# A change to a kernel

A Trainium2 kernel in raw Bass. Each change is traced through the code before it is run; then its result is given, and at the end why.

## The inputs

From the reference program:

~~~python
kernel_name = 'mk_prb_d1_jaxref_r8_616b84'
~~~

The reference program's inputs, by name, type and shape:

~~~text
L0_attn_x: float32 [4, 512, 128]
L0_attn_w_qkv: float32 [384, 128]
L0_attn_w_proj: float32 [128, 128]
L0_attn_b_proj: float32 [128]
L0_attn_rel_bias_table: float32 [32, 16]
L0_ffn_q_nw: float32 [255, 128]
L0_ffn_q_nb: float32 [255]
L0_ffn_q_w1: float32 [256, 128, 16]
L0_ffn_q_b1: float32 [256, 16]
L0_ffn_q_w2: float32 [256, 16, 128]
L0_ffn_q_b2: float32 [256, 128]
L0_ffn_k_nw: float32 [255, 128]
L0_ffn_k_nb: float32 [255]
L0_ffn_k_w1: float32 [256, 128, 16]
L0_ffn_k_b1: float32 [256, 16]
L0_ffn_k_w2: float32 [256, 16, 128]
L0_ffn_k_b2: float32 [256, 128]
L0_ffn_v_nw: float32 [255, 128]
L0_ffn_v_nb: float32 [255]
L0_ffn_v_w1: float32 [256, 128, 16]
L0_ffn_v_b1: float32 [256, 16]
L0_ffn_v_w2: float32 [256, 16, 128]
L0_ffn_v_b2: float32 [256, 128]
L0_ffn_f_nw: float32 [255, 128]
L0_ffn_f_nb: float32 [255]
L0_ffn_f_w1: float32 [256, 128, 16]
L0_ffn_f_b1: float32 [256, 16]
L0_ffn_f_w2: float32 [256, 16, 128]
L0_ffn_f_b2: float32 [256, 128]
~~~

## The kernel

This version passes the check below. Parts that the changes do not touch are left out, as marked.

~~~python
from contextlib import ExitStack
import concourse.bass as bass
from concourse import mybir
F32 = mybir.dt.float32
F32R = mybir.dt.float32r
BF16 = mybir.dt.bfloat16
I32 = mybir.dt.int32
ALU = mybir.AluOpType
ACT = mybir.ActivationFunctionType
X = mybir.AxisListType.X
P = 128
NB, NS = 4, 512
KT = NS // P
NT = NB * KT
H, D = 16, 8
HG = 4
HR = P // HG
NG = H // HG
BUCKETS = 32
SAT = 92
WIN = P + 2 * SAT
STRIP = 2 * NS - P
LEAVES, LW, NODES = 256, 16, 256
LB = P // LW
BLK = LEAVES // LB
TILES = NT + BLK
GT = 4
LOGIT_BANKS = ((2, 3), (4, 5))
PATH_BANKS = (6, 7)
CELL = LEAVES // 8 + 1
CHUNKS = 4
GROUPS = TILES // GT
NTREE = 3
TF = 3
ROW = P + 1
WROW = 2 * P + 1
U = HG * KT
LAG = 4
SLOTS = U + LAG
EARLY = 2
WEIGH_AT = 6
EPS_LN, EPS_SD = 1e-5, 1e-5
LOWEST = -3.0e38
C_ID, C_LQ, C_LK, C_HEAD, C_ONE, C_LEAF, C_B8, C_T, C_REV, C_N = 0, 128, 129, 130, 134, 138, 139, 171, 172, 300
CREDIT = {"ks": 1, "km": 1, "max": 2, "acc": 1, "osb": 1, "pv": 8, "p2": 17, "ot": 1, "pr": 1, "at": 1, "ex": 2,
          "yl": 1, "hr": 1, "hh": 1, "hm": 1, "mk": 1, "yy": 1, "st": 16}
STEPS = NB * NG
STAGE_AT = {"x": 0, "h": 2, "m": 3, "y": 5}
EVERY = 4
TREES_FROM, QK_FROM, ATT_FROM, ROUTE_FROM, F_FROM = -16, 131, 139, 174, 226
ATT_PE, ATT_DVE, ATT_ACT = {"s": 0, "p": 2, "o": 3}, {"s": 0, "o": 3}, {"s": 1, "p": 2}
def slot_of(n, at):
    return n * SLOTS + at
def stages(slot_):
    found = []
    for what, d in STAGE_AT.items():
        for first, start, count in ((0, TREES_FROM, NTREE * GROUPS), (NTREE * GROUPS, F_FROM, GROUPS)):
            k, rest = divmod(slot_ - start - d, EVERY)
            if rest == 0 and 0 <= k < count:
                found.append((what, first + k))
    return found
def qk_at(slot_):
    t = slot_ - QK_FROM
    return [t] if 0 <= t < 2 * NB else []
def attend(delays, slot_):
    return [(k, i) for i in range(NT) for k, d in reversed(delays.items()) if ATT_FROM + 2 * i + d == slot_]
def window(kt):
    return max(0, P * kt - SAT), min(NS, P * kt + P + SAT)
def backward(a):
    (step, n), (one, cols) = a.ap
    return bass.AP(tensor=a.tensor, offset=a.offset + one * (cols - 1), ap=[[step, n], [-one, cols]])
def build(nc, x, wq, wk, wv, wp, bp, table, onehot, cf, cb, nw, nb, wl, b2, out):
    bias_hi = nc.dram_tensor("bias_hi", [H, 2 * NS], F32).ap()
    bias_lo = nc.dram_tensor("bias_lo", [H, 2 * NS], F32).ap()
    bias_bf = nc.dram_tensor("bias_bf", [H, 2 * NS], BF16).ap()
    xs = [nc.dram_tensor(f"xs{t}", [TILES * P, ROW], F32).ap() for t in range(2)]
    ys = [nc.dram_tensor(f"ys{t}", [TILES * P, P], F32).ap() for t in range(NTREE)]
    ctx = ExitStack()
    with ctx:
        def sb(name, shape, dt=F32):
            return ctx.enter_context(nc.sbuf_tensor(name, shape, dt))
# ... lines 82 to 97 left out
        nbT = sb("nbT", [P, NTREE + 1, 2])
        acc = sb("acc", [P, NT, P])
        wq_s = sb("wq_s", [P, NG, P])
        wk_s = sb("wk_s", [P, NG, P])
# ... lines 102 to 104 left out
        far = sb("far", [P, 2, H])
        cst = sb("cst", [P, C_N])
        rev_r = sb("rev_r", [P, P], F32R)
        cbt = sb("cbt", [P, 2, P], BF16)
# ... lines 109 to 153 left out
        ps = ctx.enter_context(nc.psum_tensor("ps", [P, 8, NS], F32))
        OB, WB = 4, 6
        BB = {"x": 5, "h": 5, "m": 7, "y": 7}
        FB = (BB["x"], BB["m"])
        VB = (2, 3, 4, 5)
        XB = (4, 5, 0, 1)
        PJ = (1, 0)
        bank = lambda i: ps[:, i, :]
        S = {n: ctx.enter_context(nc.semaphore(n)) for n in (
            "d_ew0 d_ew1 d_ew2 d_ew3 d_x d_c d_w d_u d_b d_f d_z d_n d_sc tc pa oh hb pop nbt d_nb z_mx pl tab_in d_far aug lkc mxc "
            "sl tick rt_in rt_out ones ln_m ln_r ln_sub ln_sq ln_out xT_ps xT_sb xnT_sb tab_ps tab_sb v_ps v_sb lg bit oh5 rk rt id wsc "
            "proj p1 mt p2 pv ot at pr h ex osb ats vr qs ks km max qs2 rc norm acc "
            "lx0 lx1 lw0 lw1 st xT xTs hh hr mk hm yy yl d_nf yT_ps yT_sb "
            "g_y g_v0 g_v1 g_v2 g_v3 g_b g_o0 g_o1 g_o2 g_o3 t_ps t_sb s_ps s_mx s_ex pT_ps pT_sb o_ps y_sb y_add dv d_out").split()}
        LX, LW_ = (S["lx0"], S["lx1"]), (S["lw0"], S["lw1"])
        block = ctx.enter_context(nc.Block())
        @block.sync
        def _(sp):
            for n, k in CREDIT.items():
                sp.sem_inc(S[n], k)
            sp.dma_start(acc[:], x.rearrange("b (t p) c -> p (b t) c", p=P)).then_inc(S["d_x"], 16)
            sp.dma_start(cst[:], cf).then_inc(S["d_c"], 16)
            sp.dma_start(cbt[:], cb).then_inc(S["d_c"], 16)
            for i, t in enumerate((xTs, hr)):
# ... lines 178 to 203 left out
            def rows(n):
                t, m = divmod(n, GROUPS)
                sp.dma_start(xl[:, n % 2], xs[t % 2][m * GT * P:(m + 1) * GT * P, :].rearrange("(t p) c -> p t c", p=P)
                             ).then_inc(LX[n % 2], 16)
            def blocks(n):
                return [sp.value_load(ew[0:1, n * GT + k:n * GT + k + 1], min_val=0, max_val=4 * BLK - 1) for k in range(GT)]
            def weights(block_of, par):
                for k, e in enumerate(block_of):
                    sp.dma_start(wt[:, par, k, :], wl[bass.ds(e, 1), :, :].rearrange("a p c -> p (a c)")).then_inc(LW_[par], 16)
# ... lines 213 to 249 left out
            for b in range(NB):
                sp.wait_ge(S["y_add"], b + 1)
                sp.wait_ge(S["acc"], b + 1 + CREDIT["acc"])
                sp.dma_start(out[b].rearrange("(t p) c -> p t c", p=P), acc[:, b * KT:(b + 1) * KT, :]).then_inc(S["d_out"], 16)
            sp.wait_ge(S["d_out"], 16 * NB)
        @block.gpsimd
        def _(pool):
# ... lines 257 to 260 left out
            def settle(ins):
                done[0] += 1
                ins.then_inc(S["pl"], 1)
                pool.wait_ge(S["pl"], done[0])
            G = nc.gpsimd
            def far_rows():
# ... lines 267 to 276 left out
                pool.wait_ge(S["d_c"], 32)
                ident_jr = cst[:, C_ID:C_ID + P].rearrange("p (j r) -> p j r", r=HR)
                settle(G.tensor_tensor(rowm[:], ident_jr[:, 0], ident_jr[:, 1], ALU.add))
                settle(G.tensor_tensor(rowm[:], rowm[:], ident_jr[:, 2], ALU.add))
                settle(G.tensor_tensor(rowm[:], rowm[:], ident_jr[:, 3], ALU.add))
                settle(G.tensor_tensor(lkc[:], cst[:, C_LK:C_LK + 1], rowm[:, 28:29], ALU.subtract))
                settle(G.tensor_tensor(lkc[:], lkc[:], rowm[:, 29:30], ALU.subtract))
                G.tensor_tensor(lkc[:], lkc[:], rowm[:, 30:31], ALU.subtract).then_inc(S["lkc"], 1)
# ... lines 285 to 298 left out
            def tree_edges():
                settle(G.iota(n1, [[P, 2]], base=1, channel_multiplier=1, allow_small_or_imprecise_dtypes=True))
                settle(G.iota(row, [[1, LEAVES]], base=0, channel_multiplier=0, allow_small_or_imprecise_dtypes=True))
                settle(G.memset(wd, float(LEAVES)))
                for lv in range(1, 8):
# ... lines 304 to 325 left out
            def left_rows():
                settle(G.memset(left[:].rearrange("p a b -> p (a b)"), -1.0))
                settle(G.affine_select(left[:], left[:], [[-P, KT], [P, KT - 1]], ALU.is_ge, 0.0,
                                       base=P - SAT - 1, channel_multiplier=-1))
                pool.wait_ge(S["d_z"], 32)
                for k in range(2 * HG):
                    c = HR * (k // 2) + 25 + 3 * (k % 2)
                    G.tensor_copy(mx[:, :, c:c + 3], left[:]).then_inc(S["mxc"], 1)
            def scatter(t):
                pool.wait_ge(S["sl"], t + 1)
                if t >= 2:
                    pool.wait_ge(S["mk"], GROUPS * (t - 1) + CREDIT["mk"])
                settle(G.tensor_copy(xr[:, :, P], part_of[:, t, :]))
                for k in range(NT):
                    pool.indirect_dma_start(out=xs[t % 2][:, :], out_offset=bass.IndirectOffsetOnAxis(ap=slot[:, t, k:k + 1], axis=0),
                                            in_=xr[:, k, :], in_offset=None).then_inc(S["d_sc"], 16)
                pool.wait_ge(S["d_sc"], 16 * NT * (t + 1))
            def fetch(dst, src, idx, op, done):
                pool.indirect_dma_start(out=dst, out_offset=None, in_=src[:, :],
                                        in_offset=bass.IndirectOffsetOnAxis(ap=idx, axis=0), compute_op=op).then_inc(done, 16)
            def gather_b2(t):
                for k in range(NT):
                    fetch(yt[:, t, k, :], b2, leaf[:, t, k:k + 1], ALU.bypass, S["g_b"])
            def gather(t):
                pool.wait_ge(S["g_b"], 16 * NT * (t + 1))
                pool.wait_ge(S["st"], 16 * GROUPS * (t + 1) + CREDIT["st"])
                for k in range(NT):
                    fetch(yt[:, t, k, :], ys[t], slot[:, t, k:k + 1], ALU.add, S["g_y"] if t < 2 else S[f"g_v{k // KT}"])
                if t < 2:
                    pool.wait_ge(S["g_y"], 16 * NT * (t + 1))
# ... lines 356 to 363 left out
            pool.wait_ge(S["ln_sq"], 1)
            nc.gpsimd.tensor_tensor(acc[:], acc[:], bpb.unsqueeze(1).to_broadcast([P, NT, P]), ALU.add).then_inc(S["wsc"], 1)
            left_rows()
            scatter(0)
# ... lines 368 to 382 left out
            for b in range(NB):
                pool.wait_ge(S[f"g_o{b}"], 16 * KT)
                if b < NB - 1:
                    pool.wait_ge(S["acc"], b + 1 + CREDIT["acc"])
                part = slice(b * KT, (b + 1) * KT)
                G.tensor_tensor(acc[:, part], acc[:, part], xr[:, part, 0:P], ALU.add).then_inc(S["y_add"], 1)
        @block.vector
        def _(dve):
            V = nc.vector
            count = [0]
            def then(ins):
                count[0] += 1
                ins.then_inc(S["dv"], 1)
                dve.wait_ge(S["dv"], count[0])
            col = lambda c, n=1: cst[:, c:c + n]
            lg_bank = lambda k: bank(k).rearrange("p (t n) -> p t n", n=NODES)
            HT = NT // 2
            rev = ps[0:H, WB:WB + 2, :]
            two = lambda a: a.rearrange("p (a b) -> p a b", a=2)
            def table_high():
                dve.wait_ge(S["tab_ps"], 1)
                V.tensor_copy(two(f_hi), rev).then_inc(S["tab_sb"], 1)
            def table_low():
                dve.wait_ge(S["tab_sb"], 1)
                V.tensor_tensor(two(f_lo), rev, two(f_hi).bitcast(F32), ALU.subtract).then_inc(S["tab_sb"], 1)
                V.tensor_copy(two(f_bf), rev).then_inc(S["tab_sb"], 1)
            def inverse_root(k, nth):
                v, r, e = st[:, k, :], st[:, 6, :], st[:, 7, :]
                dve.wait_ge(S["rt_in"], nth)
                dve.wait_ge(S["rt_out"], nth)
                then(V.reciprocal(r, st[:, 5, :]))
                then(V.tensor_tensor(e, r, r, ALU.mult))
                then(V.tensor_tensor(e, e, v, ALU.mult))
                then(V.tensor_scalar(e, e, -0.5, 1.5, ALU.mult, ALU.add))
                then(V.tensor_tensor(v, r, e, ALU.mult))
            halves = (slice(0, HT), slice(HT, NT))
            wide = lambda k, part: st[:, k, part].unsqueeze(2).to_broadcast([P, HT, P])
            dve.wait_ge(S["d_x"], 16)
            for half in halves:
                then(V.tensor_reduce(st[:, 0, half], acc[:, half, :], X, ALU.add))
                then(V.tensor_scalar(st[:, 0, half], st[:, 0, half], -1.0 / P, None, ALU.mult))
                dve.sem_inc(S["ln_m"], 1)
            V.tensor_tensor(tok(t1), acc[:], st[:, 0, :].unsqueeze(2).to_broadcast([P, NT, P]), ALU.add).then_inc(S["ln_sub"], 1)
            table_high()
            dve.wait_ge(S["nbt"], 1)
            then(V.tensor_scalar(nbT[:].rearrange("p t h -> p (t h)"), ps[:, 5, 0:2 * (NTREE + 1)], -1.0, None,
                                 ALU.mult))
            dve.sem_inc(S["nbt"], 1)
            dve.wait_ge(S["ln_sq"], 1)
            V.tensor_scalar(st[:, 4, :], st[:, 1, :], 1.0 / P, EPS_LN, ALU.mult, ALU.add).then_inc(S["rt_in"], 1)
# ... lines 433 to 464 left out
            V.tensor_copy(rev_r[:], col(C_REV, P)).then_inc(S["wsc"], 1)
            V.tensor_scalar(wq_s[:], wq_s[:], float(D) ** -0.5, None, ALU.mult).then_inc(S["wsc"], 1)
# ... lines 467 to 509 left out
            def ranked(t, work, rank):
                here = work.bitcast(BF16)[:, 30 * NT:62 * NT].rearrange("p (t n) -> p t n", n=BLK)
                dve.wait_ge(S["rk"], t + 1)
                c = lambda i, n=BLK: sm[:, i, 0:n]
                then(V.tensor_scalar(whole[:], ps[:, rank[1], 0:BLK], float(P - 1), None, ALU.add))
                then(V.tensor_scalar(whole[:], whole[:], -P, None, ALU.bitwise_and))
                then(V.tensor_copy(c(0), whole[:]))
# ... lines 517 to 533 left out
            def bits_of(i):
                t, c = divmod(i, CHUNKS)
                for h in range(2):
                    dve.wait_ge(S["lg"], 2 * i + h + 1)
                    V.tensor_scalar(bitsT[:, h, c * NS:(c + 1) * NS], bank(LOGIT_BANKS[i % 2][h]), nbT[:, t, h:h + 1], None,
                                    ALU.is_gt).then_inc(S["bit"], 1)
            def places(t, work):
                cells = ps[:, 0:2, 0:NT // 2 * CELL].rearrange("p a (t n) -> p a t n", n=CELL)
                dve.wait_ge(S["hb"], t + 1)
                V.tensor_copy(work.bitcast(BF16)[:, 30 * NT:62 * NT].rearrange("p (a t n) -> p a t n", a=2, n=BLK),
                              cells[:, :, :, 0:BLK])
                then(V.tensor_scalar(leaf[:, t, :].rearrange("p (a t) -> p a t", a=2), cells[:, :, :, BLK], float(LEAVES * t), None,
                                     ALU.add))
                dve.sem_inc(S["oh5"], 1)
                then(V.tensor_scalar(part_of[:, t, :], leaf[:, t, :], LB - 1, None, ALU.bitwise_and))
            for i in range(NTREE * CHUNKS + 3):
                if i < NTREE * CHUNKS:
                    bits_of(i)
                if i == 0:
                    dve.wait_ge(S["pop"], 1)
                    V.tensor_scalar(pop[:], ps[:, PATH_BANKS[0], 0:2], -0.5, -3.0, ALU.mult, ALU.add).then_inc(S["pop"], 1)
                t, c = divmod(i, CHUNKS)
                if c == 1 and t > 0:
# ... lines 557 to 560 left out
            def split_q(n, par):
                dve.wait_ge(S["h"], 2 * n + 2)
                V.scalar_tensor_tensor(qs[:, par], qs[:, par].bitcast(F32), col(C_LQ), bank(PJ[0]), ALU.mult, ALU.add
                                       ).then_inc(S["qs"], 1)
            def split_k(n, par):
                dve.wait_ge(S["h"], 2 * n + 1)
                dve.wait_ge(S["km"], HG * n + 1)
                V.scalar_tensor_tensor(ks[:], ks[:], lkc[:, 0:1], bank(PJ[1]), ALU.mult, ALU.add).then_inc(S["ks"], 1)
                dve.wait_ge(S["ks"], n + 1 + CREDIT["ks"])
                for j in range(HG):
                    V.tensor_scalar(km[:, par, j], ks[:], hmask[:, j:j + 1], None, ALU.mult).then_inc(S["km"], 1)
            def row_max(n, g, u):
                qt, j = divmod(u, HG)
                dve.wait_ge(S["p1"], U * n + u + 1)
                dve.sem_inc(S["tick"], 1)
                b0 = P * qt
                V.tensor_tensor_reduce(out=bank(u % 2), in0=bank(u % 2), in1=strip[:, HG * g + j, b0:b0 + NS],
                                       scale=1.0, scalar=LOWEST, op0=ALU.add, op1=ALU.max,
                                       accum_out=mx[:, qt, HR * j + 24:HR * j + 25]).then_inc(S["max"], 1)
            def sub_max(n, par):
                dve.wait_ge(S["mt"], n + 1)
                V.tensor_tensor(qs[:, par], qs[:, par].bitcast(F32), bank(WB), ALU.subtract).then_inc(S["qs2"], 1)
            def normalise(n, b, g):
                dve.wait_ge(S["ot"], n + 1 + CREDIT["ot"])
                if g == 0:
                    dve.wait_ge(S["at"], b + CREDIT["at"])
                o = bank(WB).rearrange("p (t j r) -> p t j r", t=KT, r=HR)
                V.reciprocal(rc[:], o[:, :, :, D]).then_inc(S["rc"], 1)
                dve.wait_ge(S["rc"], n + 1)
                a = att[:, :, g * HG * D:(g + 1) * HG * D].rearrange("p t (j d) -> p t j d", d=D)
                V.tensor_tensor(a, o[:, :, :, 0:D], rc[:].unsqueeze(3).to_broadcast([P, KT, HG, D]), ALU.mult
                                ).then_inc(S["norm"], 1)
            def add_out(b):
                dve.wait_ge(S["pr"], b + 1 + CREDIT["pr"])
                if b == NB - 1:
                    dve.wait_ge(S["y_add"], NB)
                a = acc[:, b * KT:(b + 1) * KT, :]
                V.tensor_tensor(a, a, bank(WB).rearrange("p (t c) -> p t c", c=P), ALU.add).then_inc(S["acc"], 1)
            def stage(k, n):
                if k == "m":
                    dve.wait_ge(S["mk"], n + 1 + CREDIT["mk"])
                    dve.wait_ge(S["hr"], n + 1 + CREDIT["hr"])
                    dve.wait_ge(S["yy"], n + CREDIT["yy"])
                    V.scalar_tensor_tensor(flat(hm[:]), bank(BB[k]), col(C_LEAF), flat(hr[:]), ALU.is_equal, ALU.mult
                                           ).then_inc(S["hm"], 1)
                elif k == "y":
                    dve.wait_ge(S["yy"], n + 1 + CREDIT["yy"])
                    dve.wait_ge(S["st"], 16 * n + CREDIT["st"])
                    V.tensor_copy(flat(yl[:]), bank(BB[k])).then_inc(S["yl"], 1)
            def route_y():
                for k in range(4):
                    dve.wait_ge(S["yT_ps"], k + 1)
                    V.tensor_copy(yT[:, k * NS:(k + 1) * NS], bank(FB[k % 2])).then_inc(S["yT_sb"], 1)
                    if k % 2:
                        yield
                dve.wait_ge(S["d_nf"], 32)
                then(V.tensor_scalar(nb_f, nb_f, -1.0, None, ALU.mult))
                yield
                yield from decide(TF, nb_f, bits_f.bitcast(BF16)[:, 0:NT * NODES].rearrange("p (t n) -> p t n", n=NODES), work_f,
                                  [(k, FB[k % 2]) for k in range(8)])
                yield from ranked(TF, work_f, FB)
            def attention(k, i):
                if k == "s":
                    dve.wait_ge(S["s_ps"], i + 1)
                    V.tensor_reduce(st[:, 6, i:i + 1], bank(BB["x"]), X, ALU.max, negate=True).then_inc(S["s_mx"], 1)
                else:
                    dve.wait_ge(S["o_ps"], i + 1)
                    then(V.reciprocal(st[:, 7, i:i + 1], st[:, 5, i:i + 1]))
                    V.scalar_tensor_tensor(xr[:, i, 0:P], ps[:, BB["m"], 0:P], st[:, 7, i:i + 1], xr[:, i, 0:P],
                                           ALU.mult, ALU.add).then_inc(S["y_sb"], 1)
            route_f = route_y()
# ... lines 632 to 636 left out
                    sub_max(n, par)
                if nxt and g > 0:
                    split_k(n + 1, 1 - par)
                    split_q(n + 1, 1 - par)
                for at in range(SLOTS):
                    if at == 2 and g > 0:
                        normalise(n - 1, b, g - 1)
                    if at >= LAG and nxt:
                        row_max(n + 1, (g + 1) % NG, at - LAG)
                    for k, i in stages(slot_of(n, at)):
                        stage(k, i)
                    for k, i in attend(ATT_DVE, slot_of(n, at)):
                        attention(k, i)
                    if slot_of(n, at) >= ROUTE_FROM:
                        next(route_f, None)
                if g == NG - 1:
                    if nxt:
                        sub_max(n + 1, 1 - par)
                    normalise(n, b, g)
                    if n + 2 < STEPS:
                        split_k(n + 2, par)
                        split_q(n + 2, par)
                    add_out(b)
            dve.wait_ge(S["d_u"], 48)
            dve.wait_ge(S["lkc"], 1)
            split_k(0, 0)
            split_q(0, 0)
            dve.wait_ge(S["d_z"], 32)
            for at in range(SLOTS):
                if at >= LAG:
                    row_max(0, 0, at - LAG)
                for k, i in stages(slot_of(-1, at)):
                    stage(k, i)
            sub_max(0, 0)
            split_k(1, 1)
            split_q(1, 1)
            for n in range(STEPS):
                step(n)
        @block.scalar
        def _(act):
            A = nc.scalar
            def root(nth, k):
                act.wait_ge(S["rt_in"], nth)
                A.activation(st[:, 5, :], st[:, k, :], ACT.Sqrt).then_inc(S["rt_out"], 1)
            for i in range(NT):
                if i % (NT // 2) == 0:
                    act.wait_ge(S["ln_m"], i // (NT // 2) + 1)
                last = A.activation(tok(t2)[:, i], acc[:, i], ACT.Square, bias=st[:, 0, i:i + 1], accum_out=st[:, 1, i:i + 1])
            last.then_inc(S["ln_sq"], 1)
            root(1, 4)
            act.wait_ge(S["ln_r"], 1)
            act.wait_ge(S["ln_sub"], 1)
            for i in range(NT // 2, NT):
                last = A.activation(tok(t1)[:, i], tok(t1)[:, i], ACT.Copy, scale=st[:, 4, i:i + 1], accum_out=st[:, 2, i:i + 1])
            last.then_inc(S["ln_out"], 1)
            root(2, 3)
            root(3, 3)
            act.wait_ge(S["ln_r"], 2)
            act.wait_ge(S["ln_out"], 2)
            for i in range(NT // 2, NT):
                last = A.activation(xr[:, i, 0:P], tok(t1)[:, i], ACT.Identity, scale=st[:, 3, i:i + 1], bias=st[:, 2, i:i + 1])
            last.then_inc(S["ln_out"], 1)
            for k in range(4):
                act.wait_ge(S["xT_ps"], 4 + k + 1)
                A.activation(xn2T[:, k * NS:(k + 1) * NS], bank(XB[k]), ACT.Copy).then_inc(S["xT_sb"], 1)
            def tile_blocks(t):
                act.wait_ge(S["id"], t + 1)
                act.dma_start(ew[0:1, t * TILES:(t + 1) * TILES], ewc[0:TILES, t:t + 1]).then_inc(S[f"d_ew{t}"], 16)
            act.wait_ge(S["pop"], 2)
            for i in range(NTREE * CHUNKS):
                t, c = divmod(i, CHUNKS)
                if c == 1 and t == 2:
                    tile_blocks(0)
                for h in range(2):
                    act.wait_ge(S["pa"], 2 * i + h + 1)
                    A.activation(leafT[:, h, c * NS:(c + 1) * NS], bank(PATH_BANKS[h]), ACT.Relu, bias=pop[:, h:h + 1]
                                 ).then_inc(S["oh"], 1)
            for k in range(4):
                act.wait_ge(S["v_ps"], k + 1)
                A.activation(flat(v_all[:, 4 * k:4 * k + 4, :]), bank(VB[k]), ACT.Copy).then_inc(S["v_sb"], 1)
            tile_blocks(1)
            tile_blocks(2)
            def high(n, which, par):
                act.wait_ge(S["proj"], 2 * n + 2 - which)
                if which == 0:
                    act.wait_ge(S["p2"], U * n + 1)
                    A.activation(qs[:, par], bank(PJ[0]), ACT.Copy).then_inc(S["h"], 1)
                else:
                    act.wait_ge(S["km"], HG * n + 1)
                    A.activation(ks[:].bitcast(F32R), bank(PJ[1]), ACT.Copy).then_inc(S["h"], 1)
            def values(n, b, g, par):
                act.wait_ge(S["pv"], KT * n + 4)
                A.activation(v_aug[:, par, :, :, 0:D],
                             v_all[:, b * KT:(b + 1) * KT, g * HG * D:(g + 1) * HG * D].rearrange("p t (j d) -> p t j d", d=D),
                             ACT.Copy).then_inc(S["vr"], 1)
            def exps(n, g, u):
                kt, j = divmod(u, HG)
                act.wait_ge(S["p2"], U * n + u + 1 + CREDIT["p2"])
                act.wait_ge(S["pv"], KT * n + kt - 1 + CREDIT["pv"])
                A.activation(pt[:, kt % 2, j, :], bank(2 + u % 2), ACT.Exp).then_inc(S["ex"], 1)
            def stage(k, n, par):
                if k == "x":
                    act.wait_ge(S["xT"], n + 1)
                    act.wait_ge(S["hh"], n + CREDIT["hh"])
                    A.activation(flat(xTs[:]), bank(BB[k]), ACT.Copy).then_inc(S["xTs"], 1)
                elif k == "h":
                    act.wait_ge(S["hh"], n + 1 + CREDIT["hh"])
                    act.wait_ge(S["hm"], n + CREDIT["hm"])
                    for i in range(GT):
                        last = A.activation(hr[:, i, :], ps[:, BB[k], i * P:(i + 1) * P],
                                            ACT.Relu if n < NTREE * GROUPS else ACT.Gelu, bias=wt[:, par, i, 2 * P:WROW])
                    last.then_inc(S["hr"], 1)
            def qk_out(t):
                act.wait_ge(S["t_ps"], t + 1)
                if t == 2 * NB - 2:
                    act.wait_ge(S["st"], 16 * NTREE * GROUPS + CREDIT["st"])
                b_ = t // 2
                A.activation(kT[:, b_ * NS:(b_ + 1) * NS] if t % 2 else qT[b_], bank(BB["xm"[t % 2]]), ACT.Copy,
                             scale=1.0 if t % 2 else float(P) ** -0.5).then_inc(S["t_sb"], 1)
            def attention(k, i):
                if k == "s":
                    act.wait_ge(S["s_mx"], i + 1)
                    if i >= 2:
                        act.wait_ge(S["pT_ps"], i - 1)
                    A.activation(b_ex[i % 2], bank(BB["x"]), ACT.Exp, bias=st[:, 6, i:i + 1], accum_out=st[:, 5, i:i + 1]
                                 ).then_inc(S["s_ex"], 1)
                else:
                    act.wait_ge(S["pT_ps"], i + 1)
                    if i >= 1:
                        act.wait_ge(S["o_ps"], i)
                    A.activation(b_pT[:], bank(BB["m"]), ACT.Copy).then_inc(S["pT_sb"], 1)
            def step(n):
                b, g = divmod(n, NG)
                nxt = n + 1 < STEPS
                if nxt and g > 0:
                    high(n + 1, 1, 1 - g % 2)
                for at in range(SLOTS):
                    if (EARLY - 1 if g == 0 else 0) <= at < U:
                        exps(n, g, at)
                    if at == 0 and nxt and g > 0:
                        high(n + 1, 0, 1 - g % 2)
                    if at == 10 and nxt:
                        values(n + 1, (n + 1) // NG, (n + 1) % NG, (g + 1) % 2)
                    for k, i in stages(slot_of(n, at)):
                        stage(k, i, i % 2)
                    for k, i in attend(ATT_ACT, slot_of(n, at)):
                        attention(k, i)
                    for t in qk_at(slot_of(n, at)):
                        qk_out(t)
                act.wait_ge(S["pv"], KT * n + KT + CREDIT["pv"])
                act.wait_ge(S["ot"], n + CREDIT["ot"])
                A.activation(osb[:], bank(OB), ACT.Copy).then_inc(S["osb"], 1)
                if g == NG - 1:
                    if n + 2 < STEPS:
                        high(n + 2, 1, 1)
                        high(n + 2, 0, 1)
                    if nxt:
                        for u in range(EARLY - 1):
                            exps(n + 1, 0, u)
                    act.wait_ge(S["at"], b + 1 + CREDIT["at"])
                    act.wait_ge(S["pr"], b + CREDIT["pr"])
                    A.activation(attT[:], bank(WB), ACT.Copy).then_inc(S["ats"], 1)
            act.wait_ge(S["ones"], 2)
            act.wait_ge(S["d_b"], 48)
            high(0, 1, 0)
            high(0, 0, 0)
            values(0, 0, 0, 0)
            act.wait_ge(S["wsc"], 3)
            for at in range(SLOTS):
                for k, i in stages(slot_of(-1, at)):
                    stage(k, i, i % 2)
            high(1, 1, 1)
            high(1, 0, 1)
            for u in range(EARLY - 1):
                exps(0, 0, u)
            for n in range(STEPS):
                step(n)
        @block.tensor
        def _(pe):
            T = nc.tensor
            ident = cst[:, C_ID:C_ID + P]
            quarter = lambda b_, k: ps[:, b_, k * P:(k + 1) * P]
            pe.wait_ge(S["tab_in"], 1)
            for i, t in enumerate((xTs, hr)):
                b_ = WB + i
                last = T.matmul(ps[0:H, b_, :], tab_s, flat(t[0:BUCKETS]), start=True, stop=True)
            last.then_inc(S["tab_ps"], 1)
            pe.wait_ge(S["d_c"], 32)
            n = 2 * (NTREE + 1)
            pe.wait_ge(S["d_nb"], 16)
            T.transpose(ps[:, 5, 0:n], nb_rows, cst[0:n, C_ID:C_ID + n]).then_inc(S["nbt"], 1)
            def transposes(src, banks, halves):
                for k, b_ in enumerate(banks):
                    if k % 2 == 0:
                        pe.wait_ge(S["ln_out"], halves)
                    if halves == 4 and k >= 2:
                        pe.wait_ge(S["xnT_sb"], k - 1)
                    for i in range(4):
                        last = T.transpose(quarter(b_, i), src(4 * k + i), ident)
                    last.then_inc(S["xT_ps"], 1)
            transposes(lambda i: tok(t1)[:, i, :], range(4), 2)
            pe.wait_ge(S["nbt"], 2)
            transposes(lambda i: xr[:, i, 0:P], XB, 4)
            nws = [nodes[:, t * NODES:(t + 1) * NODES] for t in range(NTREE)]
            def logits(i):
                t, c = divmod(i, CHUNKS)
                if i >= 2:
                    pe.wait_ge(S["bit"], 2 * i - 2)
                for h in range(2):
                    T.matmul(bank(LOGIT_BANKS[i % 2][h]), nws[t][:, h * P:(h + 1) * P], xn2T[:, c * NS:(c + 1) * NS],
                             start=True, stop=True).then_inc(S["lg"], 1)
            def follow(i):
                c = i % CHUNKS
                pe.wait_ge(S["bit"], 2 * i + 2)
                if i == 0:
                    pe.wait_ge(S["pop"], 2)
                else:
                    pe.wait_ge(S["oh"], 2 * i)
                for h in range(2):
                    for k in range(2):
                        last = T.matmul(bank(PATH_BANKS[h]), paths[:, k, h * P:(h + 1) * P], bitsT[:, k, c * NS:(c + 1) * NS],
                                        start=k == 0, stop=k == 1)
                    last.then_inc(S["pa"], 1)
            def settled(i):
                t, c = divmod(i, CHUNKS)
                pe.wait_ge(S["oh"], 2 * i + 2)
                if c == 0 and t > 0:
                    pe.wait_ge(S["rt"], t)
                for k in range(4 * c, 4 * c + 4):
                    half, n = divmod(k, NT // 2)
                    for h in range(2):
                        last = T.matmul(ps[:, half, n * CELL:(n + 1) * CELL], leafT[:, h, k * P:(k + 1) * P], blks[:, h, 0:CELL],
                                        start=h == 0, stop=h == 1)
                if c == CHUNKS - 1:
                    last.then_inc(S["hb"], 1)
            def ranks(t, work, rank):
                wb = work.bitcast(BF16)
                o = wb[:, 30 * NT:62 * NT].rearrange("p (t n) -> p t n", n=BLK)
                tri, ones = cbt[:, 0], cbt[:, 1]
                pe.wait_ge(S["oh5"], t + 1)
                T.matmul(bank(rank[0]), tri, wb[:, 30 * NT:62 * NT], start=True, stop=False)
                for i in range(NT - 1):
                    T.matmul(ps[:, rank[0], (i + 1) * BLK:], ones, o[:, i:i + 1, :].to_broadcast([P, NT - 1 - i, BLK]),
                             start=False, stop=i == NT - 2)
                for i in range(NT):
                    last = T.matmul(ps[:, rank[1], 0:BLK], ones, o[:, i, :], start=i == 0, stop=i == NT - 1)
                last.then_inc(S["rk"], 1)
            pe.wait_ge(S["xnT_sb"], 4)
            pe.wait_ge(S["xT_sb"], 4)
            pe.wait_ge(S["d_n"], 16)
            def ancestors():
                pe.wait_ge(S["tc"], 1)
                pe.wait_ge(S["tab_sb"], 3)
                for h in range(2):
                    for k in range(2):
                        last = T.matmul(ps[:, PATH_BANKS[0], h:h + 1], paths[:, k, h * P:(h + 1) * P], cbt[:, 1, 0:1],
                                        start=k == 0, stop=k == 1)
                last.then_inc(S["pop"], 1)
            for i in range(NTREE * CHUNKS + 3):
                if i < NTREE * CHUNKS:
                    logits(i)
                if i == 0:
                    ancestors()
                t, c = divmod(i, CHUNKS)
                if c == 2 and t > 0:
                    ranks(t - 1, t1, (0, 1))
                if 1 <= i <= NTREE * CHUNKS:
                    follow(i - 1)
                if 2 <= i <= NTREE * CHUNKS + 1:
                    settled(i - 2)
            pe.wait_ge(S["d_w"], 16 * 5)
            for k in range(4):
                for i in range(4):
                    last = T.matmul(quarter(VB[k], i), xnT[:, (4 * k + i) * P:(4 * k + i + 1) * P], wv_s[:], start=True, stop=True)
                last.then_inc(S["v_ps"], 1)
            pe.wait_ge(S["v_sb"], 4)
            def project(n, b, g, which):
                last = T.matmul(bank(PJ[which]), (wq_s, wk_s)[which][:, g, :], xnT[:, b * NS:(b + 1) * NS],
                                start=True, stop=which == 0)
                if which:
                    last = T.matmul(bank(PJ[1]), kl[:, g, :], kr[:], start=False, stop=True)
                last.then_inc(S["proj"], 1)
            def scores_q(n, u, par):
                qt, j = divmod(u, HG)
                if u == 0:
                    pe.wait_ge(S["qs"], n + 1)
                if u < HG:
                    pe.wait_ge(S["km"], HG * n + j + 1 + CREDIT["km"])
                pe.wait_ge(S["max"], U * n + u - 1 + CREDIT["max"])
                T.matmul(bank(u % 2), qs[:, par, qt * P:(qt + 1) * P], backward(km[:, par, j, :]), start=True, stop=True
                         ).then_inc(S["p1"], 1)
            def scores_k(n, g, u, par):
                kt, j = divmod(u, HG)
                if u == 0:
                    pe.wait_ge(S["qs2"], n + 1)
                pe.wait_ge(S["ex"], U * n + u - 1 + CREDIT["ex"])
                lo, hi = window(kt)
                u0 = lo - P * kt + SAT
                T.matmul(bank(2 + u % 2), km[:, par, j, kt * P:(kt + 1) * P], qs[:, par, :], start=True, stop=False)
                for half, stop in ((u_hi, False), (u_lo, True)):
                    last = T.matmul(ps[:, 2 + u % 2, lo:hi], rev_r[:], half[:, HG * g + j, u0:u0 + hi - lo], start=False, stop=stop)
                last.then_inc(S["p2"], 1)
            def weigh(n, kt, par):
                pe.wait_ge(S["ex"], U * n + HG * kt + HG + CREDIT["ex"])
                if kt == 0:
                    pe.wait_ge(S["vr"], n + 1)
                    pe.wait_ge(S["osb"], n + CREDIT["osb"])
                for j in range(HG):
                    last = T.matmul(ps[HR * j:HR * j + HR, OB, :], v_aug[:, par, kt, j, :], pt[:, kt % 2, j, :],
                                    start=kt == 0, stop=kt == KT - 1)
                last.then_inc(S["pv"], 1)
            def max_rows(n):
                b, g = divmod(n, NG)
                pe.wait_ge(S["max"], U * n + U + CREDIT["max"])
                if n == 0:
                    pe.wait_ge(S["mxc"], 2 * HG)
                elif g == 1:
                    pe.wait_ge(S["qs2"], n)
                    pe.wait_ge(S["acc"], b + CREDIT["acc"])
                else:
                    pe.wait_ge(S["norm"], n - 1)
                for k in range(KT):
                    last = T.transpose(quarter(WB, k), mx[:, k, :], ident)
                last.then_inc(S["mt"], 1)
            def tokens_first(n):
                pe.wait_ge(S["osb"], n + 1 + CREDIT["osb"])
                if n + 1 < STEPS:
                    pe.wait_ge(S["qs2"], n + 2)
                else:
                    pe.wait_ge(S["norm"], n)
                for k in range(KT):
                    last = T.transpose(quarter(WB, k), osb[:, k * P:(k + 1) * P], ident)
                last.then_inc(S["ot"], 1)
            def output(b, following):
                pe.wait_ge(S["norm"], b * NG + NG)
                for k in range(KT):
                    last = T.transpose(quarter(WB, k), att[:, k, :], ident)
                last.then_inc(S["at"], 1)
                if following is not None:
                    scores_k(following, 0, EARLY - 1, 0)
                pe.wait_ge(S["ats"], b + 1)
                for k in range(KT):
                    last = T.matmul(quarter(WB, k), attT[:, k * P:(k + 1) * P], wp_s[:], start=True, stop=True)
                last.then_inc(S["pr"], 1)
            def stage(k, n, par):
                half = n // 2
                if k == "x":
                    pe.wait_ge(LX[par], half * 16 + 16)
                    pe.wait_ge(S["hr"], n + CREDIT["hr"])
                    for i in range(GT):
                        last = T.transpose(quarter(BB[k], i), xl[:, par, i, 0:P], ident)
                    last.then_inc(S["xT"], 1)
                elif k == "h":
                    pe.wait_ge(LW_[par], half * (16 * GT) + 16 * GT)
                    pe.wait_ge(S["xTs"], n + 1)
                    for i in range(GT):
                        last = T.matmul(quarter(BB[k], i), wt[:, par, i, 0:P], xTs[:, i, :], start=True, stop=True)
                    last.then_inc(S["hh"], 1)
                elif k == "m":
                    pe.wait_ge(S["yl"], n + CREDIT["yl"])
                    for i in range(GT):
                        last = T.transpose(quarter(BB[k], i), xl[:, par, i, P:ROW].to_broadcast([P, P]), ident)
                    last.then_inc(S["mk"], 1)
                else:
                    pe.wait_ge(S["hm"], n + 1 + CREDIT["hm"])
                    for i in range(GT):
                        last = T.matmul(quarter(BB[k], i), hm[:, i, :], wt[:, par, i, P:2 * P], start=True, stop=True)
                    last.then_inc(S["yy"], 1)
            def qk_in(t):
                if t == 0:
                    pe.wait_ge(S["hr"], NTREE * GROUPS + CREDIT["hr"])
                    pe.wait_ge(S["g_y"], 16 * NT * 2)
                elif t == 1:
                    pe.wait_ge(S["yl"], NTREE * GROUPS + CREDIT["yl"])
                else:
                    pe.wait_ge(S["t_sb"], t - 1)
                for i in range(KT):
                    last = T.transpose(quarter(BB["xm"[t % 2]], i), yt[:, t % 2, t // 2 * KT + i, :], ident)
                last.then_inc(S["t_ps"], 1)
            def y_transposed(k):
                if k < 2:
                    pe.wait_ge(S["y_sb"], NT)
                else:
                    pe.wait_ge(S["yT_sb"], k - 1)
                for i in range(4):
                    last = T.transpose(quarter(FB[k % 2], i), xr[:, 4 * k + i, 0:P], ident)
                last.then_inc(S["yT_ps"], 1)
            def y_logits(k):
                if k < 2:
                    pe.wait_ge(S["yT_sb"], 4)
                    pe.wait_ge(S["d_nf"], 32)
                else:
                    pe.wait_ge(S["bit"], 8 * TF + k - 1)
                for i in range(2):
                    last = T.matmul(ps[:, FB[k % 2], i * NODES:(i + 1) * NODES], yT[:, (2 * k + i) * P:(2 * k + i + 1) * P],
                                    nw_f, start=True, stop=True)
                last.then_inc(S["lg"], 1)
            def attention(k, i):
                b_, c = divmod(i, KT)
                if k == "s":
                    if i == 0:
                        pe.wait_ge(S["t_sb"], 2 * NB)
                    else:
                        pe.wait_ge(S["s_ex"], i)
                    T.matmul(bank(BB["x"]), qT[b_][:, c * P:(c + 1) * P], kT[:, b_ * NS:(b_ + 1) * NS], start=True, stop=True
                             ).then_inc(S["s_ps"], 1)
                elif k == "p":
# ... lines 1044 to 1046 left out
                    for k_ in range(KT):
                        last = T.transpose(quarter(BB["m"], k_), b_ex[i % 2][:, k_ * P:(k_ + 1) * P], ident)
                    last.then_inc(S["pT_ps"], 1)
                else:
# ... lines 1051 to 1057 left out
            def route_y(after):
                for k in {0: (0, 1), 1: (2, 3)}.get(after, ()):
                    y_transposed(k)
                for k in {3: (0, 1), 4: (2,), 5: (3,), 6: (4,), 7: (5,), 8: (6,), 9: (7,)}.get(after, ()):
                    y_logits(k)
                if after == 14:
                    ranks(TF, work_f, FB)
# ... lines 1065 to 1119 left out
def bucket_of(distance):
    import numpy as np
    edges = np.array([1, 2, 3, 4, 5, 6, 7, 8, 12, 16, 23, 32, 46, 64, 91])
    return (distance > 0) * (BUCKETS // 2) + np.searchsorted(edges, np.abs(distance), side="right")
def constants():
    import numpy as np
    p = np.arange(P)
    c = np.zeros((P, C_N), np.float32)
    c[:, C_ID:C_ID + P] = np.eye(P)
    c[:, C_LQ] = -((p % HR >= 2 * D) & (p % HR < 3 * D)).astype(np.float32)
# ... lines 1130 to 1141 left out
def kernel(**inp):
# ... lines 1143 to 1149 left out
    def spread(w_part, parts):
        o = np.zeros((P, NG, HG, HR), np.float32)
        v = w_part.T.reshape(P, NG, HG, D)
        for k in range(parts):
            o[:, :, :, k * D:(k + 1) * D] = v
        return o.reshape(P, NG, P)
# ... lines 1156 to 1175 left out
    args = [nc.dram_tensor(f"in_{k}", v.shape, mybir.dt.from_np(v.dtype), kind="ExternalInput").ap() for k, v in arrays.items()]
    out = nc.dram_tensor("out", (NB, NS, P), F32, kind="ExternalOutput").ap()
# ... lines 1178 to 1181 left out
~~~

## The check

Each version is built for the chip and then run in the instruction-level simulator with its race detector on. The run must end, and the outputs must be finite and agree with the reference within bounds. A version can fail by a data race, a semaphore race, a deadlock, NaN or inf, wrong values, a read of memory that it has not written, or a refusal by the build. The simulator fills memory that was never written with NaN and refuses most reads of bytes that still belong to an earlier tile.

## Change 1, to the kernel above

~~~diff
--- before.py
+++ after.py
@@ -834,8 +834,14 @@
                     for i in range(4):
                         last = T.transpose(quarter(b_, i), src(4 * k + i), ident)
                     last.then_inc(S["xT_ps"], 1)
+            def keep_running(k):
+                for _ in range(k):
+                    T.matmul(bank(XB[0]), ident, acc[:, 0:KT, :].rearrange("p a b -> p (a b)"), start=True, stop=True)
+            pe.wait_ge(S["d_x"], 16)
+            pe.wait_ge(S["nbt"], 2)
+            keep_running(4)
             transposes(lambda i: tok(t1)[:, i, :], range(4), 2)
-            pe.wait_ge(S["nbt"], 2)
+            keep_running(3)
             transposes(lambda i: xr[:, i, 0:P], XB, 4)
             nws = [nodes[:, t * NODES:(t + 1) * NODES] for t in range(NTREE)]
             def logits(i):
~~~

### Trace

1. The diff has two places, both in the tensor block.
 - A helper `keep_running(k)` issues k matmuls into `bank(XB[0])`, which is PSUM bank 4. The stationary operand is `ident`; the moving operand is `acc[:, 0:KT, :]` flattened to 512 columns. `pe.wait_ge(S["d_x"], 16)` is added, `pe.wait_ge(S["nbt"], 2)` moves ahead of the first `transposes`, and `keep_running(4)` runs.
 - Where the `nbt` wait stood, `keep_running(3)` runs between the two transpose passes. No semaphore is incremented by the added matmuls.

2. Operands. `ident` is `cst[:, C_ID:C_ID+P]`, [128,128] F32, loaded under `d_c`; PE already waited `d_c` >= 32. `acc` is [128, 16, 128] F32, so `acc[:, 0:4, :]` is a contiguous [128, 512]. The output is 512 fp32, exactly one 2 KiB bank, and each matmul has `start=True, stop=True`. Both inputs lie in SBUF and the output in PSUM, which is legal for this engine.

3. Does the moved wait form a cycle? `nbt` reaches 1 from PE's `T.transpose(ps[:, 5, 0:n], ...)`, issued before the wait. DVE raises it to 2 after `d_x`, the `ln_m` halves, `ln_sub`, `table_high()` (which needs `tab_ps`) and `nbt` >= 1. PE's `tab_ps` matmuls also come before the wait. None of these printed DVE lines needs `xT_ps`, so `nbt` = 2 is reached without the first transposes. No cycle.

4. Does bank 4 hold anything live? The table matmuls use banks 6 and 7 (`WB + i`), the `nbt` transpose uses bank 5, and the first transposes use banks 0 to 3. The next user is the second pass, `XB = (4, 5, 0, 1)`, whose k = 0 writes all four quarters of bank 4 on the same engine. The Trainium skill states that matmuls start and complete in program order, so the last data in bank 4 before `xT_ps` reaches 5 are the transposes. ACT reads bank 4 only after `xT_ps` >= 4 + 0 + 1. The junk products are never read.

5. Are the bytes of `acc` written before the first read? SP loads them with `.then_inc(S["d_x"], 16)`, and the added wait asks for 16. That covers the write before the read.

6. Who writes `acc` next, and does that writer wait for PE? Pool does:
 `pool.wait_ge(S["ln_sq"], 1)`
 `nc.gpsimd.tensor_tensor(acc[:], acc[:], bpb..., ALU.add).then_inc(S["wsc"], 1)`
 This rewrites all 16 tiles, 0 to 3 among them. `ln_sq` is raised by ACT after its sixteen Square activations, which wait only on `ln_m`, a DVE semaphore. DVE's own `acc` readers precede `ln_m` or run for `ln_sub`. Nothing in this chain passes through the added matmuls.

7. First call, four matmuls. PE enters after `nbt` = 2. On DVE that comes after both `ln_m` increments and independently of `ln_sq`. ACT's squares may end before, during or after these matmuls, and the printed wait just ahead of Pool's add is `ln_sq` alone. The printed lines therefore give no order either way. Lines 356 to 363 just ahead of Pool's wait are left out; a PE wait could stand there.

8. Second call, three matmuls. They follow `transposes(..., range(4), 2)`, whose k = 0 and k = 2 wait for `ln_out` >= 2. ACT raises its share of `ln_out` only after `root(1, 4)`, itself after the squares, so `ln_sq` is 1 by then. Pool's add has its printed wait met before these matmuls issue. Does PE wait for its completion? The add's semaphore is `wsc`, and between here and the calls PE waits on `d_x`, `nbt` and `ln_out` only. ACT reaches `wsc` >= 3 much later. The printed `ln_out` producers, the ACT Copy and Identity activations, do not depend on Pool's add. For the opposite order, Pool would have to wait for PE work after the second call, such as `xT_ps` >= 5. The printed wait is `ln_sq` alone. So Pool's write of `acc[:, 0:4]` and PE's read of it are unordered here.

9. Does the overlap disturb values? The matmul result is overwritten, and `acc` itself is only read by PE. A finite wrong output does not follow; the fault is the access pair itself.

10. Weighing: the wait move, the bank, the operands and the load of `acc` close. The read of `acc` beside Pool's in-place bias add does not: one side waits on `ln_sq`, the other on `nbt` and `ln_out`, and no semaphore joins them. The forecast is a data race on SBUF `acc`, with a small reservation for the unseen Pool lines.

Verdict before the run: it fails with a data race (chance of passing: 8 in 100).

### Result

The version failed with a data race.

~~~text
RaceCondition: Single-core race (core 0)
WRITE(acc) without proper synchronization with prior op READ(acc) which is PE instruction #26, but this WRITE is only synchronized with PE instructions through #0.
Prior Instruction I-7299 :  PE Matmult out=[dt.float32@ps_set+2048:[[4096, 128], [1, 512]]] in=[dt.float32@acc_set:[[2048, 128], [1, 512]], dt.float32@cst_set:[[300, 128], [1, 128]]] start_tensor_calc=True stop_tensor_calc=True tile_size=(128, 128) tile_position=(0, 0) 
Current Instruction I-3194 :  PL TensorTensor wait:S[ln_sq]>=1 out=[dt.float32@acc_set:[[2048, 128], [1, 2048]]] in=[dt.float32@acc_set:[[2048, 128], [1, 2048]], dt.float32@att_set:[[512, 128], [0, 16], [1, 128]]] op=AluOpType.add  update:S[wsc]++1
~~~

## Trying a fix

Step 8 found it: Pool's `TensorTensor`, released by `ln_sq` >= 1, writes `acc` while synchronized with PE only through #0, and PE #26 read `acc` into bank 4. Repair: feed both calls from a tile nobody rewrites, such as `ident`; making Pool wait would delay real work for junk.

~~~diff
--- before.py
+++ after.py
@@ -837,5 +837,5 @@
             def keep_running(k):
                 for _ in range(k):
-                    T.matmul(bank(XB[0]), ident, acc[:, 0:KT, :].rearrange("p a b -> p (a b)"), start=True, stop=True)
+                    T.matmul(bank(XB[0]), ident, ident.unsqueeze(1).to_broadcast([P, KT, P]), start=True, stop=True)
             pe.wait_ge(S["d_x"], 16)
             pe.wait_ge(S["nbt"], 2)
~~~

Both operands now come from `cst`, covered by PE's wait for `d_c` >= 32, and no printed line writes it later. The broadcast keeps 512 columns, the shape style `ranks` already uses, and bank 4 is overwritten by the transposes before ACT reads it. No wait or count changes. The remaining risks are a left-out writer of `cst` or a hidden reader of bank 4; both look unlikely. Chance of passing: 92 in 100.

The patched version passed the check.

The pass confirms that the PE reads of `acc` were the fault, and it was not run on a chip. The patch cures it: seven matmuls of 512 columns stay, fed from `ident`, and no overlap is given up. That nobody rewrites `cst` is shown for the printed lines only. The wait for `d_x` is now idle and could go: DVE passes `d_x` before it raises `nbt` to 2.

## Why change 1 failed

The rule, from the message: a write must be ordered after an earlier read of the same bytes. Before the change the printed PE lines had no read of `acc`, so they gave Pool's add no read on PE to wait for.

On a chip the racing read would give an uncertain product, but the `XB` transposes overwrite bank 4 before ACT reads it, and the Trainium skill's PSUM page gives PE program order for these writes. By the code, only the checker objects; not run on a chip.

The trace in hindsight. Steps 6 and 8 decided it, and the missing order they found holds. Step 7 left open whether lines 356 to 363 hold a PE wait; the message settles that nothing there covers the added reads. Step 9's point that the product is overwritten stands, and is why a chip's output would likely be unharmed. Step 4's closing of bank 4 agrees with the patched version, which still writes junk there ahead of the same transposes.

To carry over. When filler matmuls are added to keep PE busy, check each operand for writers on other engines, and whether a wait orders each of those writes with the new reads. A discarded product still leaves its reads to be ordered.
